# A change to a kernel

A Trainium2 kernel in raw Bass. Each change is traced through the code before it is run; then its result is given, and at the end why.

## The inputs

From the reference program:

~~~python
kernel_name = 'mk_macaron_d1_jaxref_r8_e16eb8'
_drawn_inputs = setup_inputs
def setup_inputs(seed: int=0):
    np.random.seed(seed)
    _w = jnp.asarray
    def _L0_attn_setup():
        import jax, jax.numpy as jnp
        import numpy as np
        B, S, E, H, G = (2, 256, 256, 16, 4)
        D = E // H
        key = jax.random.key(seed)
        ks = jax.random.split(key, 7)
        scale = 1.0 / np.sqrt(E)
        x = jax.random.normal(ks[0], (B, S, E), dtype=jnp.float32)
        Wq = jax.random.normal(ks[1], (H, E, D), dtype=jnp.float32) * scale
        bq = jax.random.normal(ks[2], (H, D), dtype=jnp.float32) * 0.02
        Wk = jax.random.normal(ks[3], (G, E, D), dtype=jnp.float32) * scale
        bk = jax.random.normal(ks[4], (G, D), dtype=jnp.float32) * 0.02
        Wv = jax.random.normal(ks[5], (G, E, D), dtype=jnp.float32) * scale
        bv = jax.random.normal(ks[6], (G, D), dtype=jnp.float32) * 0.02
        return {'x': x, 'Wq': Wq, 'bq': bq, 'Wk': Wk, 'bk': bk, 'Wv': Wv, 'bv': bv}
    _L0_attn_in = _L0_attn_setup()
    def _L0_ffn_setup():
        import jax, jax.numpy as jnp
        import numpy as np
        D_MODEL = 256
        D_EXPERT = 1024
        EPS = 1e-08
        def ternary_quant(w):
            scale = jnp.mean(jnp.abs(w)) + EPS
            q = jnp.clip(jnp.round(w / scale), -1.0, 1.0) * scale
            return w + jax.lax.stop_gradient(q - w)
        key = jax.random.key(seed)
        k_x, k_up, k_gate, k_down = jax.random.split(key, 4)
        std_in = 1.0 / np.sqrt(D_MODEL)
        std_exp = 1.0 / np.sqrt(D_EXPERT)
        return {'x': jax.random.normal(k_x, (4, 256, D_MODEL), dtype=jnp.float32), 'W_up': jax.random.normal(k_up, (D_EXPERT, D_MODEL), dtype=jnp.float32) * std_in, 'W_gate': jax.random.normal(k_gate, (D_EXPERT, D_MODEL), dtype=jnp.float32) * std_in, 'W_down': jax.random.normal(k_down, (D_MODEL, D_EXPERT), dtype=jnp.float32) * std_exp}
    _L0_ffn_in = _L0_ffn_setup()
    _d = {'L0_attn_x': _L0_attn_in['x'], 'L0_attn_Wq': _L0_attn_in['Wq'], 'L0_attn_bq': _L0_attn_in['bq'], 'L0_attn_Wk': _L0_attn_in['Wk'], 'L0_attn_bk': _L0_attn_in['bk'], 'L0_attn_Wv': _L0_attn_in['Wv'], 'L0_attn_bv': _L0_attn_in['bv'], 'L0_ffn_W_up': _L0_ffn_in['W_up'], 'L0_ffn_W_gate': _L0_ffn_in['W_gate'], 'L0_ffn_W_down': _L0_ffn_in['W_down']}
    _x0 = _d['L0_attn_x']
    _d['L0_attn_x'] = jax.random.normal(jax.random.fold_in(jax.random.key(seed), 1), (16, 256, 256), dtype=_x0.dtype)
    del _x0
    return _d
def setup_inputs(seed=0):
    import zlib
    import numpy as np
    out = dict(_drawn_inputs(seed))
    spreads = {}
    factors = {'L0_attn_bq': 8.0, 'L0_attn_bk': 8.0}
    for name, (base, spread) in spreads.items():
        noise = np.random.default_rng([zlib.crc32(name.encode()), seed]).standard_normal(out[name].shape)
        drawn = base * np.exp(spread * noise) if base else spread * noise
        out[name] = jnp.asarray(drawn.astype(out[name].dtype))
    for name, factor in factors.items():
        out[name] = (out[name] * factor).astype(out[name].dtype)
    return out
~~~

## The kernel

This version passes the check below. Parts that the changes do not touch are left out, as marked.

~~~python
from contextlib import ExitStack
import concourse.bass as bass
from concourse import mybir
P = 128
ALU = mybir.AluOpType
ACT = mybir.ActivationFunctionType
AXX = mybir.AxisListType.X
F32 = mybir.dt.float32
F16 = mybir.dt.float16
U32 = mybir.dt.uint32
I32 = mybir.dt.int32
RMAX = bass.bass_isa.ReduceOp.max
LN_EPS = 1e-5
# ... lines 14 to 19 left out
RSTD_STEPS = 12
def macaron_block(nc, x_in, Wq, bq, Wk, bk, Wv, bv, W_up, W_gate, W_down, out):
    NB, S, D = x_in.shape
    H, _, DH = Wq.shape
    G = Wk.shape[0]
    HPG = H // G
    F = W_up.shape[0]
    ND = D // P
    NE = F // P
    TC = 512
    TT = TC // P
    NC = NB * S // TC
    BC = TC // S
    QT = S // P
    NT = NC * TT
    HH = H // 2
# ... lines 36 to 41 left out
    with ExitStack() as ctx:
# ... lines 43 to 51 left out
        w_raw = shared[:, :].rearrange("p (m n) -> p m n", m=3)
        prob = shared[:, 0:6 * TC].rearrange("p (a i n) -> p a i n", a=2, i=3)
        oT = shared[:, 6 * TC:6 * TC + 2 * G * S].rearrange("p (a g n) -> p a g n", a=2, g=G)
        w_tern = sb("w_tern", [P, NE * D], F16)
# ... lines 56 to 59 left out
        w_scale = sb("w_scale", [P, 3])
        w_thr = sb("w_thr", [P, 3, 2])
        h_unit = sb("h_unit", [P, 2])
        y_scale = sb("y_scale", [P, 2])
# ... lines 64 to 68 left out
        qk_most = sb("qk_most", [P, 4])
        qk_bound = sb("qk_bound", [P, 4])
# ... lines 71 to 78 left out
        xh = sb("xh", [P, 2, ND, TC], F16)
        xl = sb("xl", [P, 2, ND, TC], F16)
# ... lines 81 to 85 left out
        w_neg = hl[:, 1, 0:4, :].rearrange("p e n -> p (e n)")
        xT = sb("xT", [P, ND, TC])
# ... lines 88 to 103 left out
        bank = [ctx.enter_context(nc.psum_tensor(f"bank{i}", [P, 512], F32)) for i in range(8)]
        bank16 = [b[:, :].bitcast(F16) for b in bank]
        U, GT, ACC, TR = bank[0:2], bank[2:4], bank[4:6], bank[6:8]
        SM, ST, PV, MI = bank[0:2], bank[2:5], bank[5], bank[6:8]
        MT = PV[:, S:2 * S]
        ld_w = [sem(f"ld_w{m}") for m in range(3)]
        ld_x0, ld_x1, ld_xr = sem("ld_x0"), sem("ld_x1"), sem("ld_xr")
# ... lines 111 to 116 left out
        tern_ready = sem("tern_ready")
        wtr_ready = sem("wtr_ready")
        wT_ready = sem("wT_ready")
        most_ready = sem("most_ready")
        bound_ready = sem("bound_ready")
        attn_w_ready = sem("attn_w_ready")
        ln_stats, ln_mv, ln_rstd = sem("ln_stats"), sem("ln_mv"), sem("ln_rstd")
        xn_ready = sem("xn_ready")
        xn_centred = sem("xn_centred")
        tr_ready = sem("tr_ready")
        xh_ready, xl_ready = sem("xh_ready"), sem("xl_ready")
        u_ready, g_ready = sem("u_ready"), sem("g_ready")
        silu_ready, hid_ready = sem("silu_ready"), sem("hid_ready")
        hh_ready, hl_ready = sem("hh_ready"), sem("hl_ready")
        acc_ready, res_done = sem("acc_ready"), sem("res_done")
        xT_ready = sem("xT_ready")
        qkv_ready = sem("qkv_ready")
        qkv_hi, qkv_lo = sem("qkv_hi"), sem("qkv_lo")
        vT_ready, vtr_ready, val_ready = sem("vT_ready"), sem("vtr_ready"), sem("val_ready")
# ... lines 136 to 142 left out
        otr_ready, rec_ready, onorm_ready = sem("otr_ready"), sem("rec_ready"), sem("onorm_ready")
        xadd_done = sem("xadd_done")
# ... lines 145 to 150 left out
        def _(sp):
# ... lines 152 to 173 left out
            def write_scratch(c, par):
                sp.wait_ge(qkv_lo, 3 * c + 3)
                for part, k_part, q_part in ((0, k_hi, q_hi), (1, k_lo, q_lo)):
                    sp.dma_start(k_scr[par, part].rearrange("g d t -> (g d) t"),
                                 k_part[G * DH:P, :]).then_inc(scr_written, 16)
                    sp.dma_start(q_scr[par, part].rearrange("(m h) d t -> (h d) m t", m=2),
                                 q_part[:, :, :]).then_inc(scr_written, 16)
# ... lines 181 to 193 left out
            def attention_pair(pair, last):
                c0 = 2 * pair
                for k in range(4):
                    b, odd = 2 * c0 + k, k % 2
                    c, par = c0 + k // 2, k // 2
# ... lines 199 to 207 stand in the diff
            write_scratch(0, 0)
            read_scratch(0, 0)
            write_scratch(1, 1)
# ... lines 211 to 222 left out
        def _(pool):
            steps = [0]
            def step(ins):
                steps[0] += 1
                ins.then_inc(pool_self, 1)
                pool.wait_ge(pool_self, steps[0])
# ... lines 229 to 241 left out
            step(pool.memset(k_st[64:66, :, :, :], MAX_UNIT))
            step(pool.memset(k_mx[64:P, :, :, :], 0.0))
            pool.memset(q_st[64:P, :, :, :].bitcast(U32), 0).then_inc(const_ready, 1)
            pool.wait_ge(const_ready, 3)
            pool.memset(o_norm[:, :, :], 0.0).then_inc(xadd_done, 2)
            pool.wait_ge(xadd_done, 2)
            pool.wait_ge(most_ready, 1)
            pool.partition_all_reduce(qk_bound[:, :], qk_most[:, :], P, RMAX).then_inc(bound_ready, 1)
            def causal(n, par):
                pool.wait_ge(exp_done, 3 * n + 3)
                pool.sem_inc(pool_passed)
                early = prob[:, par, 0:2, :].rearrange("p i (h q) -> p (i h) q", q=S)[:, :, 0:P]
# ... lines 254 to 258 left out
            def max_rest(b, half):
                pool.wait_ge(mx_ready, 2 * b + half + 1)
                if not isinstance(b, int) or b > 0:
                    pool.wait_ge(mx_loaded[half], 32 * b)
                pool.tensor_tensor(mx_lo[:, half, :], mx_32[:, half, :], mx_hi[:, half, :],
                                   ALU.subtract).then_inc(mxlo_ready, 1)
            def attention_pair(pair, last):
# ... lines 266 to 285 stand in the diff
            def add_output(b, n, qt):
                pool.wait_ge(onorm_ready, 2 * b + n + 3)
                tile = x[:, 2 * b + qt, :]
                pool.tensor_tensor(tile, tile, o_norm[:, qt, :], ALU.add).then_inc(xadd_done, 1)
            def centre_chunk(q, t0):
                pool.wait_ge(ln_mv, q + 1)
                pool.wait_ge(tr_ready, 2 * q)
                pool.tensor_tensor(xn[:, :, :], x[:, bass.ds(t0, TT), :], mv[:, :, 0:1].to_broadcast([P, TT, D]),
# ... lines 294 to 309 stand in the diff
                act.wait_ge(ld_w[m], 16)
# ... lines 311 to 313 left out
            def copy_weights(m):
                dst = (wT_up[:, :, :], wT_gate[:, :, :],
                       wT_down[:, :, :].rearrange("p (a n) d -> p a (n d)", a=2))[m]
# ... lines 317 to 328 stand in the diff
                        if not (isinstance(s, int) and s < 2):
# ... lines 330 to 356 stand in the diff
                act.activation(k_hi[G * DH:P, :], MI[0][G * DH:P, :], ACT.Identity,
                               bias=bkv_col[G * DH:P, :]).then_inc(qkv_hi, 1)
            def query_high(c, m):
                act.wait_ge(qkv_ready, 3 * c + m + 2)
                act.activation(q_hi[:, m, :], MI[1 - m][:, :], ACT.Identity,
                               bias=bq_col[:, m:m + 1]).then_inc(qkv_hi, 1)
            def val_copy(c, par):
                act.wait_ge(vtr_ready, c + 1)
                act.activation(val[:, par, :, :, 0:DH],
                               MI[1][:, 0:TT * G * DH].rearrange("p (t g d) -> p t g d", t=TT, g=G),
                               ACT.Copy).then_inc(val_ready, 1)
# ... lines 368 to 379 left out
            def attention_pair(pair, last):
                c0 = 2 * pair
                for k in range(4):
                    b, odd = 2 * c0 + k, k % 2
# ... lines 384 to 413 stand in the diff
                exps(1, 1)
                with act.Fori(0, NC // 2 - 1) as i:
# ... lines 416 to 424 left out
        def _(dve):
            steps = [0]
            def step(ins):
                steps[0] += 1
                ins.then_inc(dve_self, 1)
                dve.wait_ge(dve_self, steps[0])
            def scale_of(m):
                dve.wait_ge(wsum_ready, m + 1)
                step(dve.tensor_scalar(w_scale[:, m:m + 1], ACC[m % 2][:, 0:1], 1.0 / (F * D), QUANT_EPS,
# ... lines 434 to 445 stand in the diff
                if TT - 1 in tiles:
                    ins.then_inc(ln_stats, 1)
            def ln_moments(q):
                dve.wait_ge(ln_stats, q + 1)
                if not (isinstance(q, int) and q == 0):
                    dve.wait_ge(xn_ready, q)
                dve.sem_inc(dve_passed)
                for t in range(TT):
                    ins = dve.bn_aggr(mv[:, t, :], stats[:, t, :])
                ins.then_inc(ln_mv, 1)
# ... lines 456 to 477 left out
            def ln_whole(q, t0):
                ln_stats_of(q, t0, range(TT))
                ln_moments(q)
                ln_rstd_steps(q, range(RSTD_STEPS))
                ln_4(q, t0)
            def ln_4(q, t0):
                dve.wait_ge(ln_rstd, RSTD_STEPS * (q + 1))
                if not (isinstance(q, int) and q == 0):
                    dve.wait_ge(tr_ready, 2 * q)
                for t in range(TT):
# ... lines 488 to 530 stand in the diff
                    dve.wait_ge(acc_ready, NT * ph + TT * c + t + 1)
# ... lines 532 to 554 stand in the diff
                for n, op in enumerate((ALU.max, ALU.min)):
                    dve.tensor_reduce(qk_ends[:, n, 0:1], wq[:, :, :].rearrange("p t n -> p (t n)"), AXX, op)
                    dve.tensor_reduce(qk_ends[:, n, 1:2], wkv[:, :, G * DH:P], mybir.AxisListType.XY, op)
                    dve.tensor_reduce(qk_ends[:, n, 2:3], bq_col[:, :], AXX, op)
                    ins = dve.tensor_copy(qk_ends[G * DH:P, n, 3:4], bkv_col[G * DH:P, :])
                step(ins)
                dve.scalar_tensor_tensor(out=qk_most[:, :], in0=qk_ends[:, 1, :], scalar=-1.0, in1=qk_ends[:, 0, :],
                                         op0=ALU.mult, op1=ALU.max).then_inc(most_ready, 1)
                dve.wait_ge(bound_ready, 1)
                step(dve.scalar_tensor_tensor(out=qk_scale[:, 0:2], in0=qk_bound[:, 0:2], scalar=float(D),
                                              in1=qk_bound[:, 2:4], op0=ALU.mult, op1=ALU.add))
                step(dve.tensor_scalar(qk_scale[:, 0:2], qk_scale[:, 0:2], 1e-12, None, ALU.max))
                step(dve.reciprocal(qk_scale[:, 2:4], qk_scale[:, 0:2]))
                step(dve.tensor_scalar(qk_scale[:, 2:4].bitcast(U32), qk_scale[:, 2:4].bitcast(U32), EXPONENT_BITS, None,
# ... lines 569 to 581 left out
            def key_low(c):
                dve.wait_ge(qkv_hi, 3 * c + 1)
                dve.scalar_tensor_tensor(out=k_lo[G * DH:P, :], in0=MI[0][G * DH:P, :], scalar=bkv_col[G * DH:P, :],
                                         in1=k_hi[G * DH:P, :], op0=ALU.add, op1=ALU.subtract).then_inc(qkv_lo, 1)
            def query_low(c, m):
# ... lines 587 to 602 stand in the diff
                dve.reciprocal(o_rec[:, qt, :], heads[:, :, DH]).then_inc(rec_ready, 1)
                dve.wait_ge(rec_ready, 2 * b + n + 1)
                dve.wait_ge(xadd_done, 2 * b + 2 - n)
                dve.tensor_tensor(o_norm[:, qt, :].rearrange("p (h d) -> p h d", d=DH), heads[:, :, 0:DH],
                                  o_rec[:, qt, :].unsqueeze(2).to_broadcast([P, H, DH]),
                                  ALU.mult).then_inc(onorm_ready, 1)
            def attention_pair(pair, last):
                c0 = 2 * pair
# ... lines 611 to 652 stand in the diff
                    attention_pair(i, False)
                attention_pair(NC // 2 - 1, True)
            scale_of(0)
            step(dve.reciprocal(h_unit[:, 1:2], w_scale[:, 0:1]))
            step(dve.tensor_scalar(h_unit[:, 0:1], h_unit[:, 1:2], 0.5, None, ALU.mult))
# ... lines 658 to 664 stand in the diff
        def _(pe):
            def weight_sum(m):
                pe.wait_ge(abs_ready, m + 1)
                if m == 2:
# ... lines 669 to 684 stand in the diff
                        ins = pe.transpose(TR[d][:, t * P:(t + 1) * P], xn[:, t, d * P:(d + 1) * P], ident32[:, :])
                    ins.then_inc(tr_ready, 1)
            def feed_forward(ph):
# ... lines 688 to 696 left out
                def down_half(c, par, t, half):
# ... lines 698 to 700 left out
                    for e in range(half * 4, half * 4 + 4):
                        for part in (hh, hl):
                            ins = pe.matmul(ACC[t % 2][:, 0:D], part[:, par, e, t * P:(t + 1) * P], wT_down[:, e, :],
# ... lines 704 to 721 stand in the diff
                            if e == 5:
                                weight_transposes(2)
                if ph == 0:
# ... lines 725 to 753 stand in the diff
                pe.sem_inc(pe_passed)
                for t in range(TT):
                    ins = pe.transpose(MI[1][:, t * G * DH:(t + 1) * G * DH], vT[:, t * P:(t + 1) * P],
# ... lines 757 to 806 left out
            def output_transposes(b, k, qt, last_reader):
                pe.wait_ge(oT_ready, G * (b + 1) + 1)
                pe.wait_ge(*last_reader)
                for g in range(G):
                    ins = pe.transpose(MI[qt][:, g * P:(g + 1) * P], oT[:, k % 2, g, qt * P:(qt + 1) * P], ident32[:, :])
                ins.then_inc(otr_ready, 1)
            def attention_pair(pair, last):
                c0 = 2 * pair
                for k in range(4):
                    b, odd = 2 * c0 + k, k % 2
                    c, par = c0 + k // 2, k // 2
                    for g in range(G):
# ... lines 819 to 830 stand in the diff
                        if g == 0 and not odd:
                            pe.wait_ge(val_ready, c + 1)
                        pe.wait_ge(oT_ready, n + 1)
                        if g in (0, 2) and not end:
                            max_transposes(b + 1, k + 1, g // 2)
# ... lines 836 to 883 stand in the diff
                with pe.Fori(0, NC // 2 - 1) as i:
# ... lines 885 to 912 left out
~~~

## The check

Each version is built for the chip and then run in the instruction-level simulator with its race detector on. The run must end, and the outputs must be finite and agree with the reference within bounds. A version can fail by a data race, a semaphore race, a deadlock, NaN or inf, wrong values, a read of memory that it has not written, or a refusal by the build. The simulator fills memory that was never written with NaN and refuses most reads of bytes that still belong to an earlier tile.

## Change 1, to the kernel above

~~~diff
--- before.py
+++ after.py
@@ -199,9 +199,9 @@
                     for g in range(G):
                         if g in (0, 2) and not (last and k == 3):
                             load_max(b + 1, k + 1, g // 2)
+                        if odd and g == 1 and not last:
+                            write_scratch(c + 2, par)
                         if odd and g == 2 and not last:
-                            write_scratch(c + 2, par)
-                        if odd and g == 3 and not last:
                             sp.wait_ge(st_ready, 3 * G * (b + 1))
                             read_scratch(c + 2, par)
             sp.wait_ge(const_ready, 3)
@@ -266,20 +266,19 @@
                 c0 = 2 * pair
                 for k in range(4):
                     b, odd = 2 * c0 + k, k % 2
+                    c = c0 + k // 2
                     for g in range(G):
                         end = last and k == 3
                         if g in (0, 2) and not end:
                             max_rest(b + 1, g // 2)
-                        if not odd and g == 1 and not last:
-                            scale_chunk(NC + c0 + k // 2 + 2)
-                        if odd and g == 3:
-                            add_output(b - 1, 1, 0)
+                        if odd and g in (1, 2):
+                            add_output(b - 1, g - 1, 2 - g)
                         if not (end and g >= 2):
                             causal(4 * b + g + 2, g % 2)
-                        if not odd and g == 0 and not last:
-                            centre_chunk(NC + c0 + k // 2 + 2, TT * (c0 + k // 2 + 2))
-                        if odd and g == 2:
-                            add_output(b - 1, 0, 1)
+                        if not odd and g == 3 and not last:
+                            centre_chunk(NC + c + 3, (TT * (c + 3)) % NT)
+                        if odd and g == 2 and not last:
+                            scale_chunk(NC + c + 3)
                     if odd:
                         add_output(b, 0, 0)
                         add_output(b, 1, 1)
@@ -294,16 +293,26 @@
                                    ALU.subtract).then_inc(xn_centred, 1)
             def scale_chunk(q):
                 pool.wait_ge(ln_rstd, RSTD_STEPS * (q + 1))
-                pool.wait_ge(xn_centred, q - NC - 1)
+                pool.wait_ge(xn_centred, q)
                 pool.tensor_tensor(xn[:, :, :], xn[:, :, :], rstd[:, :].unsqueeze(2).to_broadcast([P, TT, D]),
                                    ALU.mult).then_inc(xn_ready, 1)
+            def normed_chunk(q, t0):
+                centre_chunk(q, t0)
+                scale_chunk(q)
+            with pool.Fori(1, NC) as c:
+                normed_chunk(c, TT * c)
+            normed_chunk(NC, 0)
+            normed_chunk(NC + 1, TT)
             max_rest(0, 0)
             max_rest(0, 1)
+            normed_chunk(NC + 2, 2 * TT)
             causal(0, 0)
             causal(1, 1)
             with pool.Fori(0, NC // 2 - 1) as i:
                 attention_pair(i, False)
             attention_pair(NC // 2 - 1, True)
+            with pool.Fori(1, NC) as c:
+                normed_chunk(2 * NC + c, TT * c)
         @block.scalar
         def _(act):
             def abs_sum(m):
@@ -317,12 +326,12 @@
                 for t in range(2):
                     act.wait_ge(wtr_ready, 2 * m + t + 1)
                     act.activation(dst[:, t, :], bank16[2 * m + t], ACT.Copy).then_inc(wT_ready, 1)
-            def x_high(n, q, par):
-                for d in range(ND):
-                    act.wait_ge(tr_ready, 2 * q + d + 1)
-                    act.activation(xh[:, par, d, :], TR[d][:, :], ACT.Copy).then_inc(xh_ready, 1)
+            def x_high(n, q, par, d):
+                act.wait_ge(tr_ready, 2 * q + d + 1)
+                act.activation(xh[:, par, d, :], TR[d][:, :], ACT.Copy).then_inc(xh_ready, 1)
             def feed_forward(ph):
-                def chunk(c, par, nxt):
+                def chunk(c, par, nxt, tail=False):
+                    first = ph == 0 and isinstance(c, int) and c == 0
                     for e in range(NE):
                         s = 64 * ph + NE * c + e
                         act.wait_ge(u_ready, s + 1)
@@ -330,27 +339,37 @@
                             act.wait_ge(hid_ready, s - 1)
                         act.activation(silu[:, e % 2, :], U[e % 2][:, :], ACT.Silu,
                                        scale=w_scale[:, 0:1]).then_inc(silu_ready, 1)
+                        if nxt and e == 6:
+                            x_high(NC * ph + c + 1, 2 * NC * ph + c + 1, 1 - par, 0)
                         act.wait_ge(hid_ready, s + 1)
                         act.activation(hh[:, par, e, :], hid[:, e % 2, :], ACT.Copy).then_inc(hh_ready, 1)
-                        if nxt and e == 5:
-                            x_high(NC * ph + c + 1, 2 * NC * ph + c + 1, 1 - par)
-                        if ph == 0 and isinstance(c, int) and c == 0 and e == 6:
+                        if nxt and e == 6:
+                            x_high(NC * ph + c + 1, 2 * NC * ph + c + 1, 1 - par, 1)
+                        if tail and e == 6:
+                            xT_copy(0)
+                        if tail and e == 7:
+                            project_high(0)
+                            query_high(0, 0)
+                        if first and e == 6:
                             copy_weights(2)
-                x_high(NC * ph, 2 * NC * ph, 0)
                 if ph == 0:
+                    for d in range(ND):
+                        x_high(0, 0, 0, d)
                     copy_weights(1)
                     abs_sum(2)
                 chunk(0, 0, True)
                 with act.Fori(0, NC // 2 - 1) as i:
                     chunk(2 * i + 1, 1, True)
                     chunk(2 * i + 2, 0, True)
-                chunk(NC - 1, 1, False)
+                chunk(NC - 1, 1, False, ph == 0)
             def xT_copy(c):
                 for d in range(ND):
                     act.wait_ge(tr_ready, 2 * (NC + c) + d + 1)
                     act.activation(xT[:, d, :], MI[d][:, :], ACT.Copy).then_inc(xT_ready, 1)
             def project_high(c):
                 act.wait_ge(qkv_ready, 3 * c + 1)
+                if isinstance(c, int) and c == 0:
+                    act.wait_ge(attn_w_ready, 3)
                 act.activation(vT[:, :], MI[0][0:G * DH, :], ACT.Identity, bias=bkv_col[0:G * DH, :]).then_inc(vT_ready, 1)
                 if not (isinstance(c, int) and c == 0):
                     act.wait_ge(scr_written, 16 * N_SCR * c)
@@ -384,30 +403,35 @@
                     c, par = c0 + k // 2, k // 2
                     for g in range(G):
                         n, end = 4 * b + g, last and k == 3
-                        if not odd and g == 3 and not last:
-                            xT_copy(c + 2)
                         act.wait_ge(pv_ready, n + 1)
                         if g in (0, 2) and not end:
                             max_copy(b + 1, g // 2)
                         act.activation(oT[:, odd, g, :], PV[:, 0:S], ACT.Copy).then_inc(oT_ready, 1)
                         if odd and g == 3 and not last:
                             val_copy(c + 2, par)
-                        if odd and not last:
-                            if g == 0:
+                        if not last:
+                            if not odd and g == 2:
                                 project_high(c + 2)
-                            if g in (1, 2):
-                                query_high(c + 2, g - 1)
+                            if not odd and g == 3:
+                                query_high(c + 2, 0)
+                            if odd and g == 0:
+                                query_high(c + 2, 1)
                         if not (end and g >= 2):
                             exps(n + 2, g % 2)
+                        if not odd and g == 0 and not last:
+                            xT_copy(c + 2)
+                        if last and k == 2 and g == 0:
+                            for d in range(ND):
+                                x_high(NC, 2 * NC, 0, d)
             def attention():
-                act.wait_ge(attn_w_ready, 3)
-                for c in range(2):
-                    xT_copy(c)
-                    project_high(c)
-                    query_high(c, 0)
-                    query_high(c, 1)
-                    val_copy(c, c)
+                query_high(0, 1)
+                val_copy(0, 0)
+                xT_copy(1)
+                project_high(1)
+                query_high(1, 0)
                 max_copy(0, 0)
+                query_high(1, 1)
+                val_copy(1, 1)
                 max_copy(0, 1)
                 act.sem_inc(oT_ready)
                 exps(0, 0)
@@ -434,12 +458,15 @@
                                        ALU.mult, ALU.add))
                 dve.tensor_scalar(w_thr[:, m, 0:1], w_scale[:, m:m + 1], 0.5, None, ALU.mult)
                 step(dve.tensor_scalar(w_thr[:, m, 1:2], w_scale[:, m:m + 1], -0.5, None, ALU.mult))
-            def ternary(m):
-                if m:
+            def ternary(m, quarters=range(4)):
+                if m and 0 in quarters:
                     dve.wait_ge(wtr_ready, 2 * m)
-                step(dve.tensor_scalar(w_neg, w_raw[:, m, :], w_thr[:, m, 1:2], None, ALU.is_lt))
-                dve.scalar_tensor_tensor(out=w_tern[:, :], in0=w_raw[:, m, :], scalar=w_thr[:, m, 0:1],
-                                         in1=w_neg, op0=ALU.is_gt, op1=ALU.subtract).then_inc(tern_ready, 1)
+                size = NE * D // 4
+                cols = slice(quarters[0] * size, (quarters[-1] + 1) * size)
+                step(dve.tensor_scalar(w_neg[:, cols], w_raw[:, m, cols], w_thr[:, m, 1:2], None, ALU.is_lt))
+                dve.scalar_tensor_tensor(out=w_tern[:, cols], in0=w_raw[:, m, cols], scalar=w_thr[:, m, 0:1],
+                                         in1=w_neg[:, cols], op0=ALU.is_gt,
+                                         op1=ALU.subtract).then_inc(tern_ready, len(quarters))
             def ln_stats_of(q, t0, tiles):
                 for t in tiles:
                     ins = dve.bn_stats(stats[:, t, :], x[:, t0 + t, :])
@@ -488,43 +515,57 @@
                     ins = dve.tensor_scalar(xn[:, t, :], x[:, t0 + t, :], mv[:, t, 0:1], rstd[:, t:t + 1],
                                             ALU.subtract, ALU.mult)
                 ins.then_inc(xn_ready, 1)
-            def x_low(n, par):
-                for d in range(ND):
-                    dve.wait_ge(xh_ready, 2 * n + d + 1)
-                    dve.tensor_tensor(xl[:, par, d, :], TR[d][:, :], xh[:, par, d, :],
-                                      ALU.subtract).then_inc(xl_ready, 1)
+            def x_low(n, par, d):
+                dve.wait_ge(xh_ready, 2 * n + d + 1)
+                dve.tensor_tensor(xl[:, par, d, :], TR[d][:, :], xh[:, par, d, :],
+                                  ALU.subtract).then_inc(xl_ready, 1)
             def feed_forward(ph):
-                def chunk(c, par, down, nxt):
+                def chunk(c, par, down, nxt, tail=False):
                     q = 2 * NC * ph + c + 1
-                    first = isinstance(c, int) and c == 0
+                    t0 = 0 if tail else TT * (c + 1)
+                    first = ph == 0 and isinstance(c, int) and c == 0
                     for e in range(NE):
                         s = 64 * ph + NE * c + e
-                        if nxt and e == 0:
-                            if ph:
-                                dve.wait_ge(xadd_done, 2 + TT * (c + 2))
-                            else:
-                                dve.wait_ge(ld_x1 if first else ld_xr, 16)
-                            ln_stats_of(q, TT * (c + 1), range(TT))
                         dve.wait_ge(silu_ready, s + 1)
                         dve.wait_ge(g_ready, s + 1)
                         dve.scalar_tensor_tensor(out=hid[:, e % 2, :], in0=silu[:, e % 2, :], scalar=h_unit[:, 0:1],
                                                  in1=GT[e % 2][:, :], op0=ALU.mult, op1=ALU.mult).then_inc(hid_ready, 1)
-                        if nxt and e == 1:
-                            ln_moments(q)
-                        if nxt and e == 2:
-                            ln_rstd_steps(q, range(RSTD_STEPS))
-                        if nxt and e == 3:
-                            ln_4(q, TT * (c + 1))
-                        if ph == 0 and first and e == 1:
-                            scale_of(2)
-                            ternary(2)
-                            step(dve.tensor_tensor(y_scale[:, 0:1], w_scale[:, 0:1], w_scale[:, 1:2], ALU.mult))
-                            step(dve.tensor_tensor(y_scale[:, 1:2], y_scale[:, 0:1], w_scale[:, 2:3], ALU.mult))
+                        if nxt or tail:
+                            if e == 0:
+                                if tail:
+                                    dve.wait_ge(res_done, 2 + 2 * TT)
+                                elif ph:
+                                    dve.wait_ge(xadd_done, 2 + TT * (c + 2))
+                                else:
+                                    dve.wait_ge(ld_x1 if first else ld_xr, 16)
+                                ln_stats_of(q, t0, range(0, 2))
+                            if e == 1:
+                                ln_stats_of(q, t0, range(2, 4))
+                                ln_moments(q)
+                            if e in (2, 3):
+                                ln_rstd_steps(q, range(6 * e - 12, 6 * e - 8))
+                        if first and e in (1, 2, 3, 4):
+                            if e == 1:
+                                scale_of(2)
+                            ternary(2, range(e - 1, e))
+                            if e == 4:
+                                step(dve.tensor_tensor(y_scale[:, 0:1], w_scale[:, 0:1], w_scale[:, 1:2], ALU.mult))
+                                step(dve.tensor_tensor(y_scale[:, 1:2], y_scale[:, 0:1], w_scale[:, 2:3], ALU.mult))
+                        if tail:
+                            if e in (4, 5):
+                                ln_stats_of(q + 1, TT, range(2 * e - 8, 2 * e - 6))
+                            if e == 6:
+                                ln_moments(q + 1)
+                            if e in (6, 7):
+                                ln_rstd_steps(q + 1, range(6 * e - 36, 6 * e - 30))
                         dve.wait_ge(hh_ready, s + 1)
                         dve.tensor_tensor(hl[:, par, e, :], hid[:, e % 2, :], hh[:, par, e, :],
                                           ALU.subtract).then_inc(hl_ready, 1)
-                        if nxt and e == 5:
-                            x_low(NC * ph + c + 1, 1 - par)
+                        if (nxt or tail) and e in (2, 3):
+                            ln_rstd_steps(q, range(6 * e - 8, 6 * e - 6))
+                        if nxt and e == 6:
+                            for d in range(ND):
+                                x_low(NC * ph + c + 1, 1 - par, d)
                         if down and e % 2:
                             residual(c - 1, e // 2)
                 def residual(c, t):
@@ -532,23 +573,31 @@
                     tile = x[:, TT * c + t, :]
                     dve.scalar_tensor_tensor(out=tile, in0=ACC[t % 2][:, 0:D], scalar=y_scale[:, 1:2], in1=tile,
                                              op0=ALU.mult, op1=ALU.add).then_inc(res_done, 1)
-                q0 = 2 * NC * ph
-                if ph:
-                    dve.wait_ge(xadd_done, 2 + TT)
-                else:
+                if ph == 0:
                     dve.wait_ge(ld_x0, 16)
-                ln_whole(q0, 0)
-                if ph == 0:
+                    ln_whole(0, 0)
                     scale_of(1)
                     ternary(1)
-                x_low(NC * ph, 0)
+                    for d in range(ND):
+                        x_low(0, 0, d)
                 chunk(0, 0, False, True)
+                if ph == 0:
+                    scale_projections()
                 with dve.Fori(0, NC // 2 - 1) as i:
                     chunk(2 * i + 1, 1, True, True)
                     chunk(2 * i + 2, 0, True, True)
-                chunk(NC - 1, 1, True, False)
-                for t in range(TT):
-                    residual(NC - 1, t)
+                chunk(NC - 1, 1, True, False, ph == 0)
+                if ph == 0:
+                    key_low(0)
+                    residual(NC - 1, 0)
+                    query_low(0, 0)
+                    residual(NC - 1, 1)
+                    query_low(0, 1)
+                    residual(NC - 1, 2)
+                    residual(NC - 1, 3)
+                else:
+                    for t in range(TT):
+                        residual(NC - 1, t)
             def scale_projections():
                 dve.wait_ge(ld_attn, 16 * 10)
                 step(dve.memset(qk_ends[:, :, :], 0.0))
@@ -587,16 +636,15 @@
                 dve.wait_ge(qkv_hi, 3 * c + m + 2)
                 dve.scalar_tensor_tensor(out=q_lo[:, m, :], in0=MI[1 - m][:, :], scalar=bq_col[:, m:m + 1],
                                          in1=q_hi[:, m, :], op0=ALU.add, op1=ALU.subtract).then_inc(qkv_lo, 1)
-            def row_max(n, seq_par, g, j, norm=None, between=(), after=()):
+            def row_max(n, seq_par, g, j, norm, steps):
                 h = HPG * g + j
                 dve.wait_ge(sm_ready, HPG * n + j + 1)
                 dve.sem_inc(dve_passed)
                 dve.tensor_tensor_reduce(sm_out[:, j % 2, 0:P], SM[j % 2][:, 0:P], mask[:, P:S], 1.0, MASKED,
                                          ALU.add, ALU.max, rowmax[:, seq_par, 0, h:h + 1])
-                ln_rstd_steps(norm, between)
+                ln_rstd_steps(norm, steps)
                 dve.tensor_tensor_reduce(sm_out[:, j % 2, P:P + S], SM[j % 2][:, P:P + S], mask[:, :], 1.0, MASKED,
                                          ALU.add, ALU.max, rowmax[:, seq_par, 1, h:h + 1]).then_inc(sm_done, 1)
-                ln_rstd_steps(norm, after)
             def normalise(b, n, qt):
                 heads = MI[qt][:, :].rearrange("p (h w) -> p h w", w=VW)
                 dve.wait_ge(otr_ready, 2 * b + n + 1)
@@ -611,42 +659,50 @@
                 for k in range(4):
                     b, odd = 2 * c0 + k, k % 2
                     c = c0 + k // 2
-                    q = NC + c + 2
+                    q = NC + c + 3
                     for g in range(G):
                         lead = (4 * b + g + 6, (k + (g + 6) // 4) % 2, (g + 2) % 4)
                         ahead = not (last and (k == 3 or (k == 2 and g >= 2)))
+                        norm = () if last else {(0, 3): range(0, 4), (1, 0): range(4, 8),
+                                                (1, 1): range(8, 12)}.get((odd, g), ())
                         for j in range(HPG):
-                            norm_at = () if odd or last else {(0, 3): (0, 1), (1, 0): (2, 3, 4), (1, 1): (5, 6, 7),
-                                                              (1, 2): (8, 9), (1, 3): (10, 11)}.get((g, j), ())
                             if ahead:
-                                row_max(*lead, j, q, norm_at[0:1], norm_at[1:])
-                            if not odd and not last and g == 0:
-                                if j < 2:
-                                    ln_stats_of(q, TT * (c + 2), range(2 * j, 2 * j + 2))
-                                if j == 2:
+                                row_max(*lead, j, q, norm[j:j + 1])
+                            if not odd and not last:
+                                if g == 1 and j == 0:
+                                    dve.wait_ge(xadd_done, TT * c + 1)
+                                if (g == 1 and j < 3) or (g == 2 and j == 0):
+                                    t = j if g == 1 else 3
+                                    ln_stats_of(q, (TT * (c + 3)) % NT, range(t, t + 1))
+                                if g == 2 and j == 1:
                                     ln_moments(q)
-                            if odd and j == 0 and g in (2, 3):
-                                normalise(b - 1, g - 2, 3 - g)
-                            if odd and j == 2 and not last:
-                                if g == 0:
+                                if g == 2 and j == 3:
                                     key_low(c + 2)
-                                if g in (1, 2):
-                                    query_low(c + 2, g - 1)
+                                if g == 3 and j == 2:
+                                    query_low(c + 2, 0)
+                            if odd and g == 0 and j == 2 and not last:
+                                query_low(c + 2, 1)
+                            if last and k == 2 and g == 1 and j in (0, 1):
+                                x_low(NC, 0, j)
+                            if odd and g < 2 and j == 3:
+                                normalise(b - 1, g, 1 - g)
                     if odd:
                         normalise(b, 0, 0)
                         normalise(b, 1, 1)
             def attention():
-                for c in range(2):
-                    q = NC + c
-                    dve.wait_ge(res_done, 2 + TT * (c + 1))
-                    ln_whole(q, TT * c)
-                    key_low(c)
-                    query_low(c, 0)
-                    query_low(c, 1)
+                key_low(1)
                 dve.wait_ge(const_ready, 2)
+                q = NC + 2
                 for n in range(6):
                     for j in range(HPG):
-                        row_max(n, n // G, n % G, j)
+                        norm = range(4 * (n - 2) + j, 4 * (n - 2) + j + 1) if 2 <= n < 5 else ()
+                        row_max(n, n // G, n % G, j, q, norm)
+                        if n == 0:
+                            ln_stats_of(q, 2 * TT, range(j, j + 1))
+                    if n == 1:
+                        ln_moments(q)
+                    if n < 2:
+                        query_low(1, n)
                 dve.wait_ge(val_ready, 2)
                 dve.memset(o_rec[:, 0, 0:1], 0.0).then_inc(onorm_ready, 2)
                 with dve.Fori(0, NC // 2 - 1) as i:
@@ -658,7 +714,6 @@
             ternary(0)
             dve.memset(newton[:, :, :], 0.0).then_inc(res_done, 2)
             feed_forward(0)
-            scale_projections()
             attention()
             feed_forward(1)
         @block.tensor
@@ -669,16 +724,16 @@
                     pe.wait_ge(tern_ready, 1)
                 pe.matmul(ACC[m % 2][:, 0:1], ones[:, :], w_sum[:, m:m + 1], start=True, stop=True).then_inc(wsum_ready, 1)
             def weight_transposes(m):
-                pe.wait_ge(tern_ready, m + 1)
+                pe.wait_ge(tern_ready, 4 * (m + 1))
                 for t in range(2):
                     for j in range(8):
                         n, d = (j, t) if m < 2 else (4 * t + j // 2, j % 2)
                         at = n * D + d * P if m < 2 else d * F + n * P
                         ins = pe.transpose(bank16[2 * m + t][:, j * P:(j + 1) * P], w_tern[:, at:at + P], ident16[:, :])
                     ins.then_inc(wtr_ready, 1)
-            def x_transposes(q, ready):
+            def x_transposes(q, ready, tiles=range(ND)):
                 pe.wait_ge(xn_ready, q + 1)
-                for d in range(ND):
+                for d in tiles:
                     for ready_sem, count in ready[d]:
                         pe.wait_ge(ready_sem, count)
                     for t in range(TT):
@@ -704,18 +759,22 @@
                                             start=(e == 0 and part is hh), stop=(e == NE - 1 and part is hl))
                     if half:
                         ins.then_inc(acc_ready, 1)
-                def chunk(c, par, down, nxt):
+                def chunk(c, par, down, nxt, tail=False):
                     n = NC * ph + c
                     pe.wait_ge(xl_ready, 2 * n + 2)
                     for e in range(NE):
                         s = 64 * ph + NE * c + e
                         up_gate(s, e, par)
                         if down:
-                            if e == 0:
-                                pe.wait_ge(hl_ready, s)
+                            if e < 2:
+                                pe.wait_ge(hl_ready, s - 4 + 3 * e)
                             down_half(c - 1, 1 - par, e // 2, e % 2)
-                        if nxt and e == 4:
-                            x_transposes(2 * NC * ph + c + 1, [[(xl_ready, 2 * n + 1)], [(xl_ready, 2 * n + 2)]])
+                        if (nxt or tail) and e == 5:
+                            outputs_left = [[(onorm_ready, 2 * NB + 1)], [(onorm_ready, 2 * NB + 2)]]
+                            x_transposes(2 * NC * ph + c + 1, outputs_left if ph and isinstance(c, int) and c == 0 else
+                                         [[(xl_ready, 2 * n + 1)], [(xl_ready, 2 * n + 2)]])
+                        if tail and e > 5:
+                            project_both(0, e - 6)
                         if ph == 0 and isinstance(c, int) and c == 0:
                             if e == 0:
                                 weight_sum(2)
@@ -725,29 +784,44 @@
                     x_transposes(0, [[], []])
                     weight_transposes(1)
                     pe.wait_ge(wT_ready, 4)
-                else:
-                    x_transposes(2 * NC, [[(onorm_ready, 2 * NB + 1)], [(onorm_ready, 2 * NB + 2)]])
                 chunk(0, 0, False, True)
                 if ph == 0:
                     pe.wait_ge(wT_ready, 6)
                 with pe.Fori(0, NC // 2 - 1) as i:
                     chunk(2 * i + 1, 1, True, True)
                     chunk(2 * i + 2, 0, True, True)
-                chunk(NC - 1, 1, True, False)
-                pe.wait_ge(hl_ready, 64 * (ph + 1))
+                chunk(NC - 1, 1, True, False, ph == 0)
                 for t in range(TT):
-                    down_half(NC - 1, 1, t, 0)
-                    down_half(NC - 1, 1, t, 1)
-            def project(c, m, d):
-                if d == 0:
+                    for half in range(2):
+                        if t == 0:
+                            pe.wait_ge(hl_ready, 64 * (ph + 1) - 4 + 4 * half)
+                        down_half(NC - 1, 1, t, half)
+                    if ph == 0:
+                        if t == 0:
+                            project_both(0, 2)
+                        if t == 1:
+                            val_transposes(0, (qkv_lo, 2))
+                        if t == 2:
+                            x_transposes(NC + 1, [[(qkv_lo, 3)], [(val_ready, 1)]])
+                        if t == 3:
+                            project_both(1, 0)
+            def project(c, m, part):
+                half, d = part // ND, part % ND
+                cols = slice(half * S, (half + 1) * S)
+                if part == 0:
+                    if isinstance(c, int) and c == 0 and m == 0:
+                        pe.wait_ge(attn_w_ready, 3)
                     if m < 2:
                         pe.wait_ge(xT_ready, 2 * c + 2)
                     else:
                         pe.wait_ge(qkv_lo, 3 * c + 1)
                 w = wkv[:, :, :] if m == 0 else wq[:, :, (m - 1) * P:m * P]
-                ins = pe.matmul(MI[m % 2][:, :], w[:, d, :], xT[:, d, :], start=(d == 0), stop=(d == ND - 1))
-                if d == ND - 1:
+                ins = pe.matmul(MI[m % 2][:, cols], w[:, d, :], xT[:, d, cols], start=(d == 0), stop=(d == ND - 1))
+                if part == 2 * ND - 1:
                     ins.then_inc(qkv_ready, 1)
+            def project_both(c, m):
+                for part in range(2 * ND):
+                    project(c, m, part)
             def val_transposes(c, last_reader):
                 pe.wait_ge(vT_ready, c + 1)
                 pe.wait_ge(*last_reader)
@@ -819,12 +893,12 @@
                         n, end = 4 * b + g, last and k == 3
                         lead = (n + 6, k + (g + 6) // 4, (g + 2) % 4)
                         ahead = not (end or (last and k == 2 and g >= 2))
-                        m = {(1, 0): 1, (1, 1): 2}.get((odd, g)) if not last else None
+                        m = None if last or odd or g == 0 else g - 1
                         if ahead:
                             if not odd and g == 2:
                                 pe.wait_ge(st_loaded[1 - par], 16 * N_ST * (pair + par + 1))
                             max_scores(*lead, range(0, 1))
-                        if m:
+                        if m is not None:
                             project(c + 2, m, 0)
                         if ahead:
                             max_scores(*lead, range(1, 2))
@@ -836,48 +910,45 @@
                         outputs(n, k, g)
                         if odd and g == 3 and not last:
                             val_transposes(c + 2, (onorm_ready, 2 * b + 1))
+                        if m is not None:
+                            project(c + 2, m, 1)
                         if ahead:
                             max_scores(*lead, range(2, 3))
                         ahead2 = (n + 2, b + (g + 2) // 4, k + (g + 2) // 4, (g + 2) % 4)
                         if not (end and g >= 2):
                             scores(*ahead2, range(0, 2))
-                        if not odd and g == 3 and not last:
-                            project(c + 2, 0, 0)
+                        if m is not None:
+                            project(c + 2, m, 2)
+                        nxt = 2 * NC if last else NC + c + 2
+                        if not odd and g == 0 and not (last and k == 0):
+                            x_transposes(nxt, [[(onorm_ready, 2 * b + 1)], []], range(0, 1))
+                        if odd and g < 2:
+                            output_transposes(b - 1, k - 1, 1 - g, (qkv_lo, 3 * (c + 2) + 2 + g) if not last else
+                                              (onorm_ready, 2 * b - g) if k == 1 else (xl_ready, 2 * NC + 2 - g))
                         if odd and g == 3:
                             output_transposes(b, k, 0, (onorm_ready, 2 * b + 2))
                         if ahead:
                             max_scores(*lead, range(3, HPG))
                         if not (end and g >= 2):
                             scores(*ahead2, range(2, 3))
-                        if not odd and g == 3 and not last:
-                            project(c + 2, 0, 1)
-                        if m:
-                            project(c + 2, m, 1)
-                        if not odd and g == 2 and not last:
-                            x_transposes(NC + c + 2, [[(onorm_ready, 2 * b + 1)], [(onorm_ready, 2 * b + 2)]])
-                        if odd and g == 1:
-                            output_transposes(b - 1, k - 1, 1, (onorm_ready, 2 * b) if last else
-                                              (qkv_lo, 3 * (c + 2) + 2))
-                        if odd and g == 2:
-                            output_transposes(b - 1, k - 1, 0, (onorm_ready, 2 * b - 1) if last else
-                                              (qkv_lo, 3 * (c + 2) + 3))
+                        if m is not None:
+                            project(c + 2, m, 3)
+                        if not odd and g == 0 and not (last and k == 0):
+                            x_transposes(nxt, [[], [(onorm_ready, 2 * b + 2)]], range(1, 2))
                         if odd and g == 3:
                             output_transposes(b, k, 1, (onorm_ready, 2 * b + 1) if last else (val_ready, c + 3))
             def attention():
-                pe.wait_ge(attn_w_ready, 3)
-                pe.wait_ge(res_done, NT + 2)
-                for c in range(2):
-                    x_transposes(NC + c, [[(xl_ready, 2 * NC)], [(xl_ready, 2 * NC)]] if c == 0
-                                 else [[(qkv_lo, 3)], [(val_ready, 1)]])
-                    for m in range(3):
-                        project(c, m, 0)
-                        project(c, m, 1)
-                    val_transposes(c, (qkv_lo, 3 * c + 2))
                 pe.wait_ge(st_loaded[0], 16 * N_ST)
                 for n in range(6):
                     max_scores(n, n // G, n % G)
+                    if n < 2:
+                        project_both(1, n + 1)
                     if n in (2, 4):
+                        if n == 2:
+                            pe.wait_ge(res_done, NT + 2)
                         max_transposes(0, 0, n // 2 - 1)
+                    if n == 3:
+                        val_transposes(1, (qkv_lo, 5))
                 pe.wait_ge(val_ready, 2)
                 for n in range(2):
                     scores(n, 0, 0, n)
~~~

### Trace

1. The diff, hunk by hunk.
- sync: `write_scratch` moves to odd g==1 and `read_scratch` to odd g==2.
- Pool: `add_output` moves to odd g 1 and 2; `centre_chunk` and `scale_chunk` handle chunk c+3, and t0 is taken modulo NT. `normed_chunk` is new and is called for q = 1..NC+2 and for 2NC+1 up. `scale_chunk` now waits `xn_centred` >= q.
- ACT: `x_high` takes one d and sits at e==6. A `tail` in the last chunk runs `xT_copy(0)`, `project_high(0)`, `query_high(0, 0)`. Attention calls move earlier.
- DVE: `ternary` is cut into quarters. LN statistics and Newton steps are spread over e, and `ln_4` is gone from `chunk`. `scale_projections()` moves between `chunk(0, ...)` and the loop of phase 0. The pair loop is reordered.
- PE: `tern_ready` counts are times 4; x transposes move to e==5; projections are split into four parts; there is tail work after chunk 7, and last-reader waits change.

2. Constants: NB=16, S=256, TC=512, so NC = 8, TT=4, NT = 32. Chunk numbers q: 0..7 in phase 0, 8..15 in attention, 16..23 in phase 1.

3. Who makes `xn` for each q? q=0 comes from DVE `ln_whole(0, 0)`, the only remaining call of `ln_4`. Pool makes q=1..7 in the first Fori, then 8, 9, 10. The pairs make q = NC+c+3 with c=0..5, which is 11..16, with t0 = 32 % 32 = 0 at q=16. The last loop makes 17..23. `xn_centred` equals q after the centre of q, so `wait_ge(xn_centred, q)` is exact. Each q is covered once.

4. Do the Newton steps of a phase chunk cover 0..11? At e=2 they run range(0,4) then range(4,6); at e=3, range(6,10) then range(10,12). For the tail's second chunk, e=6 gives range(0,6) and e=7 gives range(6,12). Twelve increments each, matching `RSTD_STEPS * (q + 1)`.

5. Quartered `ternary(2)`: 2048 columns, 512 per quarter, run at e=1..4. `w_neg` lies in `hl[:, 1, ...]` while chunk 0 writes `hl[:, 0, ...]`. `tern_ready` goes 4, 8, then 9 to 12. PE waits for 12 at e==5, and the last quarter is issued at DVE e==4, before anything there that depends on this wait.

6. When can Pool start `normed_chunk(1)`? Its program runs in order. After the memsets stand, unchanged and unconditional, `pool.wait_ge(most_ready, 1)` and `pool.partition_all_reduce(qk_bound..., qk_most...)`. Only after them come the Fori(1, NC) and its `normed_chunk(c, TT * c)`. So no Pool normalisation can begin before `most_ready` is 1.

7. Who increments `most_ready`? The printed increment is in `scale_projections`: `.then_inc(most_ready, 1)` on the write of `qk_most`. DVE now calls it in `feed_forward(0)` after `chunk(0, 0, False, True)`. The call that followed `feed_forward(0)` is removed. So `most_ready` stays 0 throughout DVE's chunk 0.

8. Does chunk 0 need anything from Pool? It has nxt=True, q=1.
- DVE e=0..3: statistics of tiles 4..7 after `ld_x1`, moments with `xn_ready` >= 1 (met by q=0), and the twelve steps. None of these needs Pool's new work. DVE no longer writes `xn` for q=1.
- PE at e==5: `x_transposes(1, ...)` begins with `pe.wait_ge(xn_ready, q + 1)`, which is 2. `xn_ready` is 1, from `ln_4` of q=0. The second increment can only be that of Pool's `scale_chunk(1)`.
- PE therefore stops after `up_gate` of e=5 and issues no `up_gate` for e=6.
- ACT at e==6 waits `u_ready` >= 7, and even past that its `x_high(1, 1, 1, 0)` would wait `tr_ready` >= 3 with 2 present from q=0.
- DVE finishes e=5 and at e==6 waits `silu_ready` >= 7. It never leaves chunk 0.

9. The chain closed: Pool waits for `most_ready` from DVE after chunk 0; DVE waits for silu of e=6 from ACT; ACT waits for PE's up product; PE waits for `xn_ready` 2 from Pool. Could a hidden line break it? Part of Pool's setup and the body of `up_gate` are left out, but the printed `most_ready` wait lies ahead of every `normed_chunk`, and no printed line other than `scale_projections` raises that semaphore. Even if PE could issue further up products, ACT's `tr_ready` wait and DVE's `xh_ready` >= 3 wait in `x_low(1, 1, 0)` depend on the same transposes.

10. Why did the earlier order not stop here? There DVE did `ln_4(q, TT * (c + 1))` itself at e==3 in every phase-0 chunk, so Pool could sit at `most_ready` through the whole of phase 0. The change gives Pool that work and leaves the wait in front of it. Moving `scale_projections` earlier is one chunk too late, since chunk 0 already consumes q=1.

11. Remaining places, briefly. PE output transposes at odd g=0 write MI[1] after `qkv_lo` 3(c+2)+2, the count of `query_low` m=0, which reads MI[1]; g=1 writes MI[0] after +3. In the last pair, at k==1, 2b and 2b-1 are the normalise counts of the previous sequence for MI[1] and MI[0]; at k==3, `xl_ready` 2NC+2 and 2NC+1 name the readers of TR[1] and TR[0]. DVE's `wait_ge(xadd_done, TT * c + 1)` at c=5 asks for 21, well above the 6 that chunk 0's adds reach, so q=16 reads finished tiles. These counts hold, but lie beyond the stop.

12. Weighing: the wait cycle of steps 6 to 9 is met in chunk 0 of the first feed-forward, on every schedule, since each engine follows its own program and the missing increments have no other printed source. No earlier race or bad value was found. The forecast is a hang, with Pool at `most_ready`, PE at `xn_ready` 2, and ACT and DVE held behind them.

Verdict before the run: it deadlocks (chance of passing: 3 in 100).

### Result

The version deadlocked.

~~~text
DeadlockException: Deadlock detected!
simulate(): machine quiescent with 6 timeline(s) still parked — deadlock:
  Core 0: PL waits for DVE, DVE waits for ACT, ACT waits for PE, PE waits for PL.
  The program has branches, so an instruction said to be still to come may never run.
  Core 0: PL is stuck at I-306 (PartitionAllReduce, kernel.py:249): most_ready (Sem115) is 0 and must be >= 1. DVE I-2199 (TensorScalarPtr, kernel.py:610) would add 1, but comes 17 instructions after I-2174, where DVE is stuck.
  Core 0: DVE is stuck at I-2174 (EventSemaphore, just before kernel.py:531): silu_ready (Sem128) is 6 and must be >= 7. ACT I-910 (Activation, kernel.py:340) would add 1, but comes 1 instruction after I-909, where ACT is stuck; 57 more instructions would add to it.
  Core 0: ACT is stuck at I-909 (EventSemaphore, just before kernel.py:340): u_ready (Sem126) is 6 and must be >= 7. PE I-4617 (Matmult, kernel.py:749) would add 1, but comes 28 instructions after I-4586, where PE is stuck; 57 more instructions would add to it.
  Core 0: PE is stuck at I-4586 (EventSemaphore, just before kernel.py:740): xn_ready (Sem121) is 1 and must be >= 2. PL I-331 (TensorTensor, kernel.py:297) would add 1, but comes 10 instructions after I-306, where PL is stuck; 6 more instructions would add to it.
  Core 0: SP is stuck at I-70 (DMACopy, kernel.py:177): qkv_lo (Sem137) is 0 and must be >= 3. DVE I-2761 (TensorScalarPtr, kernel.py:633) would add 1, but comes 274 instructions after I-2174, where DVE is stuck; 11 more instructions would add to it.
~~~

## Trying a fix

Steps 6 to 9 found it: Pool I-306 needs `most_ready` 1 (0), DVE I-2174 `silu_ready` 7 (6), ACT I-909 `u_ready` 7 (6), PE I-4586 `xn_ready` 2 (1). Chunk 1's normalisation must precede Pool's wait. Same slip, likely: ACT puts `max_copy(0, 0)` before `query_high(1, 1)`, which DVE's n==1 `query_low` needs first.

~~~diff
--- before.py
+++ after.py
@@ -246,6 +246,4 @@
             pool.memset(o_norm[:, :, :], 0.0).then_inc(xadd_done, 2)
             pool.wait_ge(xadd_done, 2)
-            pool.wait_ge(most_ready, 1)
-            pool.partition_all_reduce(qk_bound[:, :], qk_most[:, :], P, RMAX).then_inc(bound_ready, 1)
             def causal(n, par):
                 pool.wait_ge(exp_done, 3 * n + 3)
@@ -300,5 +298,8 @@
                 centre_chunk(q, t0)
                 scale_chunk(q)
-            with pool.Fori(1, NC) as c:
+            normed_chunk(1, TT)
+            pool.wait_ge(most_ready, 1)
+            pool.partition_all_reduce(qk_bound[:, :], qk_most[:, :], P, RMAX).then_inc(bound_ready, 1)
+            with pool.Fori(2, NC) as c:
                 normed_chunk(c, TT * c)
             normed_chunk(NC, 0)
@@ -430,6 +431,6 @@
                 project_high(1)
                 query_high(1, 0)
+                query_high(1, 1)
                 max_copy(0, 0)
-                query_high(1, 1)
                 val_copy(1, 1)
                 max_copy(0, 1)
~~~

Pool's chunk 1 needs only `ln_mv` 2, `tr_ready` 2 and `ln_rstd` 24, all supplied inside chunk 0, so `xn_ready` reaches 2; the reduction then meets `scale_projections`. The peeled call and `Fori(2, NC)` keep every q once. `query_high(1, 1)` needs only PE's n==1 projection, which precedes the maximum transposes at n==2. The remaining risk is a hidden race in the rescheduled attention or in left-out waits that the run never reached. Chance of passing: 62 in 100.

The patched version passed the check.

The pass confirms that the first cycle is gone. The hang is cured; the reduction gives up its place ahead of Pool's chunk 1. Swapping `query_high(1, 1)` guessed at `max_copy`'s left-out body and was not tested alone. "Must precede" is too strong: `most_ready` could rise before chunk 0. "Needs only" omits `xn_centred` 1, and `tr_ready` 2 comes before chunk 0. The patched version was not run on a chip.

## Why change 1 failed

The rule is that a cycle of semaphore waits never ends, since each engine executes its own program in order; it follows from the code and the message. In the passing kernel the same Pool wait was harmless, because DVE made the phase-0 `xn` itself with `ln_4(q, TT * (c + 1))`. A chip would hang too, since the waits are in the program; the hang page of the Trainium skill lists an unsatisfiable set of semaphore waits as a cause.

The trace in hindsight. Steps 6 to 9 decided it.

Step 10 is false in "in every phase-0 chunk": the old `ln_4` call stood under `nxt`, and `chunk(NC - 1, 1, True, False)` has it False, so it ran in chunks 0 to 6 only. This does not touch the cause.

Step 9 left the body of `up_gate` open; `u_ready` at 6 settles that one count comes per e. Step 11's counts lie beyond the stop; the patched version passed with them unchanged.

To carry over. When work that an early loop consumes moves to another engine, list every wait that stands before it in that engine's program and check that no increment it needs is itself held, directly or through other engines, behind a consumer of the work. Here moving the increment earlier was still one chunk too late.
